# A change to a kernel

A Trainium2 kernel in Tile for eight cores. Each change is traced through the code before it is run; then its result is given, and at the end why.

## The inputs

From the reference program:

~~~python
kernel_name = 'mk_decoder_postln_d1_seqx_r8_268561'
~~~

The reference program's inputs, by name, type and shape, before any split over the cores:

~~~text
x: bfloat16 [16, 128, 256]
ctx_2048: bfloat16 [16, 128, 256]
L0_attn_Wq: bfloat16 [256, 256]
L0_attn_bq: bfloat16 [256]
L0_attn_Wk: bfloat16 [64, 256]
L0_attn_bk: bfloat16 [64]
L0_attn_Wv: bfloat16 [64, 256]
L0_attn_bv: bfloat16 [64]
L0_attn_Wo: bfloat16 [256, 256]
L0_attn_bo: bfloat16 [256]
L0_attn_q_gain: bfloat16 [16]
L0_xattn_time_decay: bfloat16 [256]
L0_xattn_time_first: bfloat16 [256]
L0_ffn_up_weight: bfloat16 [1024, 256]
L0_ffn_down_weight: bfloat16 [256, 1024]
L0_ffn_up_scale: bfloat16 [1024]
L0_ffn_down_scale: bfloat16 [256]
L0_ffn_output_scale: bfloat16 [1]
~~~

## The kernel

This version passes the check below. Lines that stand in the diff are not repeated here, as marked.

~~~python
import numpy as np
import ml_dtypes
from concourse import mybir
BF = mybir.dt.bfloat16
F32 = mybir.dt.float32
ALU = mybir.AluOpType
ACTF = mybir.ActivationFunctionType
AX = mybir.AxisListType
BIG = -1.0e30
NEG = -1.0e38
def input_shard_spec():
    s = ("core_a", "core_b", "hbm")
    return {"x": (s, None, None), "ctx_2048": (s, None, None)}
def _consts():
    bf = ml_dtypes.bfloat16
    p = np.arange(128)
    inv = 1.0 / 10000.0 ** (np.arange(0, 16, 2, dtype=np.float32) / 16)
    fr = np.outer(p.astype(np.float32), inv).astype(np.float32)
    cos, sin = np.cos(fr), np.sin(fr)
    rope = np.zeros((128, 2, 20, 16), np.float32)
    rope[:, 0, :, :8] = cos[:, None]
    rope[:, 0, :, 8:] = cos[:, None]
    rope[:, 1, :, :8] = sin[:, None]
# ... lines 24 to 56 stand in the diff
        xt = cp.tile([128, 2, 256], BF, name="xt")
        ct = cp.tile([128, 2, 256], BF, name="ct")
        wq = cp.tile([128, 2, 256], BF, name="wq")
        wkv = cp.tile([128, 256], BF, name="wkv")
        wo = cp.tile([128, 2, 256], BF, name="wo")
# ... lines 62 to 137 stand in the diff
            V.scalar_tensor_tensor(out=rr[:, b, 0:16], in0=rr[:, b, 0:16], scalar=0.25, in1=gain[:],
                                   op0=ALU.mult, op1=ALU.mult)
        for b in range(2):
            t1 = wk.tile([128, 20, 16], BF, name="t1")
            t2 = wk.tile([128, 20, 16], BF, name="t2")
            V.tensor_mul(out=t1[:], in0=qkb[b][:], in1=rope[:, 0])
            G.tensor_mul(out=t2[:, :, 0:8], in0=qkb[b][:, :, 8:16], in1=rope[:, 1, :, 0:8])
# ... lines 145 to 314 stand in the diff
            xT2 = wk.tile([128, 2, 128], BF, name="xT2")
            V.tensor_copy(out=xT2[:], in_=pt[:])
            hd = wk.tile([128, 8, 128], BF, name="hd")
            for hh in range(2):
                ph = ps.tile([128, 4, 128], F32, tag=("sc", "st")[hh], name="ph")
                for i in range(4):
# ... lines 321 to 345 stand in the diff
~~~

## The check

Each version is built for the chip and then run in the instruction-level simulator with its race detector on. The run must end, and the outputs must be finite and agree with the reference within bounds. A version can fail by a data race, a semaphore race, a deadlock, NaN or inf, wrong values, a read of memory that it has not written, or a refusal by the build. The simulator fills memory that was never written with NaN and refuses most reads of bytes that still belong to an earlier tile. Tile gives a tile its slot at its first write; tiles of one tag take their slots in the order in which the code first writes them, while other ready work may be reordered; a deadlock over slots is found when the kernel is built.

## Change 1, to the kernel above

~~~diff
--- before.py
+++ after.py
@@ -24,33 +24,33 @@
     rope[:, 1, :, 8:] = -sin[:, None]
     ident = np.eye(128, dtype=np.float32)
     r = np.arange(64)
-    q = np.arange(128)
-    qa = (q[None] == r[:, None]).astype(np.float32)
-    qb = (q[None] == 64 + r[:, None]).astype(np.float32)
-    qb[63] = (q < 64)
-    ka = np.where(q[None] > r[:, None], BIG, 0.0)
-    kb = np.where(q[None] > 64 + r[:, None], BIG, 0.0)
-    kb[63] = BIG
-    tail = np.zeros((64, 2, 8, 128), np.float32)
-    tail[:, 0, :4] = qa[:, None]
-    tail[:, 1, :4] = qb[:, None]
-    tail[:, 0, 4:] = ka[:, None]
-    tail[:, 1, 4:] = kb[:, None]
-    sel = np.zeros((4, 4, 128), np.float32)
-    for g in range(4):
-        sel[g, g] = 1.0
+    tail = np.zeros((128, 1088), np.float32)
+    for blk in range(8):
+        if blk < 4:
+            c = ((p[:, None] % 64) == r[None]).astype(np.float32)
+        else:
+            c = np.where((p[:, None] % 64) > r[None], BIG, 0.0)
+        tail[:, blk * 128 + 64:blk * 128 + 128] = c
+    sel = np.zeros((128, 12, 128), np.float32)
+    for pp in range(2):
+        for gp in range(2):
+            sel[pp * 4 + 2 * gp, pp * 2 + gp, 0:64] = 1.0
+            sel[pp * 4 + 2 * gp + 1, pp * 2 + gp, 64:128] = 1.0
+        for g in range(4):
+            sel[pp * 4 + g, 4 + pp * 4 + g, :] = 1.0
     return {
+        "ident": ident.astype(bf),
         "rope": rope.reshape(128, 640).astype(bf),
-        "ident": ident.astype(bf),
-        "tail": tail.reshape(64, 2048).astype(bf),
-        "sel": sel.reshape(4, 512).astype(bf),
+        "tail": tail.astype(bf),
+        "sel": sel.reshape(128, 1536).astype(bf),
     }
 def kernel(tc, ins, outs):
     nc = tc.nc
     out = outs[0]
-    x, ctx = ins["x"], ins["ctx_2048"]
     cst = {k: nc.inline_tensor(v, name="c_" + k) for k, v in _consts().items()}
     V, S, G, T = nc.vector, nc.scalar, nc.gpsimd, nc.tensor
+    ld, la, lg = nc.sync.dma_start, nc.scalar.dma_start, nc.gpsimd.dma_start
+    inp = {k: v[:] for k, v in ins.items()}
     with tc.sbuf_pool(name="cp", bufs=1) as cp, tc.sbuf_pool(name="wk", bufs=2) as wk, \
             tc.psum_pool(name="ps", bufs=2) as ps:
         ident = cp.tile([128, 128], BF, name="ident")
@@ -62,76 +62,89 @@
         up = cp.tile([128, 8, 256], BF, name="up")
         dn = cp.tile([128, 2, 1024], BF, name="dn")
         rope = cp.tile([128, 2, 20, 16], BF, name="rope")
-        sel = cp.tile([4, 4, 128], BF, name="sel")
-        brow = cp.tile([1, 384], BF, name="brow")
-        borow = cp.tile([1, 256], BF, name="borow")
-        rows = cp.tile([12, 128], BF, name="rows")
+        sel = cp.tile([128, 12, 128], BF, name="sel")
+        brow = cp.tile([128, 640], BF, name="brow")
+        rows = cp.tile([4, 128], BF, name="rows")
         gain = cp.tile([128, 16], BF, name="gain")
+        usb = cp.tile([128, 1024], BF, name="usb")
         dsb = cp.tile([128, 256], BF, name="dsb")
         osb = cp.tile([128, 1], BF, name="osb")
-        qk = [[cp.tile([128, 8, 128], BF, name=f"qk{b}{h}") for h in range(2)] for b in range(2)]
-        nc.sync.dma_start(out=ident[:], in_=cst["ident"][:])
-        nc.sync.dma_start(out=xt[:], in_=x[:].rearrange("b p d -> p b d"))
-        nc.scalar.dma_start(out=wq[:], in_=ins["L0_attn_Wq"][:].rearrange("(t p) d -> p t d", p=128))
-        nc.scalar.dma_start(out=wkv[0:64, :], in_=ins["L0_attn_Wk"][:, :])
-        nc.scalar.dma_start(out=wkv[64:128, :], in_=ins["L0_attn_Wv"][:, :])
-        nc.sync.dma_start(out=brow[:, 0:256], in_=ins["L0_attn_bq"][:].unsqueeze(0))
-        nc.sync.dma_start(out=brow[:, 256:320], in_=ins["L0_attn_bk"][:].unsqueeze(0))
-        nc.sync.dma_start(out=brow[:, 320:384], in_=ins["L0_attn_bv"][:].unsqueeze(0))
-        nc.sync.dma_start(out=rope[:].rearrange("p a h d -> p (a h d)"), in_=cst["rope"][:])
-        nc.scalar.dma_start(out=gain[:], in_=ins["L0_attn_q_gain"][:].partition_broadcast(128))
-        for b in range(2):
-            for h in range(2):
-                nc.sync.dma_start(out=qk[b][h][64:128].rearrange("p a k -> p (a k)"),
-                                  in_=cst["tail"][:, h * 1024:(h + 1) * 1024])
-        nc.sync.dma_start(out=sel[:].rearrange("p a k -> p (a k)"), in_=cst["sel"][:])
-        nc.sync.dma_start(out=ct[:], in_=ctx[:].rearrange("b p d -> p b d"))
-        nc.sync.dma_start(out=wo[:], in_=ins["L0_attn_Wo"][:].rearrange("(t p) d -> p t d", p=128))
-        nc.sync.dma_start(out=borow[:], in_=ins["L0_attn_bo"][:].unsqueeze(0))
-        nc.sync.dma_start(out=rows[0:2, :], in_=ins["L0_xattn_time_decay"][:].rearrange("(a p) -> a p", p=128))
-        nc.sync.dma_start(out=rows[2:4, :], in_=ins["L0_xattn_time_first"][:].rearrange("(a p) -> a p", p=128))
-        nc.sync.dma_start(out=rows[4:12, :], in_=ins["L0_ffn_up_scale"][:].rearrange("(a p) -> a p", p=128))
-        nc.sync.dma_start(out=up[:], in_=ins["L0_ffn_up_weight"][:].rearrange("(t p) d -> p t d", p=128))
-        nc.sync.dma_start(out=dn[:], in_=ins["L0_ffn_down_weight"][:].rearrange("(t p) d -> p t d", p=128))
-        nc.sync.dma_start(out=dsb[:], in_=ins["L0_ffn_down_scale"][:].partition_broadcast(128))
-        nc.sync.dma_start(out=osb[:], in_=ins["L0_ffn_output_scale"][:].partition_broadcast(128))
-        ones = cp.tile([1, 128], BF, name="ones")
+        tk = [cp.tile([128, 1088], BF, name=f"tk{b}") for b in range(2)]
+        G.memset(brow[:], 0.0)
+        ld(out=xt[:], in_=inp["x"].rearrange("b p d -> p b d"))
+        la(out=wq[:], in_=inp["L0_attn_Wq"].rearrange("(t p) d -> p t d", p=128))
+        ld(out=ident[:], in_=cst["ident"][:])
+        la(out=wkv[0:64, :], in_=inp["L0_attn_Wk"])
+        ld(out=wkv[64:128, :], in_=inp["L0_attn_Wv"])
+        lg(out=brow[0:1, 0:256], in_=inp["L0_attn_bq"].unsqueeze(0))
+        lg(out=brow[0:1, 256:320], in_=inp["L0_attn_bk"].unsqueeze(0))
+        lg(out=brow[0:1, 320:384], in_=inp["L0_attn_bv"].unsqueeze(0))
+        ld(out=rope[:].rearrange("p a h d -> p (a h d)"), in_=cst["rope"][:])
+        ld(out=gain[:], in_=inp["L0_attn_q_gain"].partition_broadcast(128))
+        for b in range(2):
+            ld(out=tk[b][:], in_=cst["tail"][:])
+        ld(out=sel[:].rearrange("p a k -> p (a k)"), in_=cst["sel"][:])
+        ld(out=up[:], in_=inp["L0_ffn_up_weight"].rearrange("(t p) d -> p t d", p=128))
+        lg(out=brow[0:1, 384:640], in_=inp["L0_attn_bo"].unsqueeze(0))
+        ld(out=wo[:], in_=inp["L0_attn_Wo"].rearrange("(t p) d -> p t d", p=128))
+        ld(out=dn[:], in_=inp["L0_ffn_down_weight"].rearrange("(t p) d -> p t d", p=128))
+        ld(out=ct[:], in_=inp["ctx_2048"].rearrange("b p d -> p b d"))
+        ld(out=rows[0:2, :], in_=inp["L0_xattn_time_decay"].rearrange("(a p) -> a p", p=128))
+        ld(out=rows[2:4, :], in_=inp["L0_xattn_time_first"].rearrange("(a p) -> a p", p=128))
+        ld(out=usb[:], in_=inp["L0_ffn_up_scale"].partition_broadcast(128))
+        ld(out=dsb[:], in_=inp["L0_ffn_down_scale"].partition_broadcast(128))
+        ld(out=osb[:], in_=inp["L0_ffn_output_scale"].partition_broadcast(128))
+        ones = cp.tile([128, 128], BF, name="ones")
         V.memset(ones[:], 1.0)
         mhalf = cp.tile([128, 1], F32, name="mhalf")
-        G.memset(mhalf[:], -0.5)
+        V.memset(mhalf[:], -0.5)
         epsq = cp.tile([128, 1], F32, name="epsq")
         V.memset(epsq[:], 1.1920929e-07)
-        tk = [cp.tile([128, 576], BF, name=f"tk{b}") for b in range(2)]
-        for b in range(2):
-            G.memset(tk[b][:], 0.0)
-        xT = [cp.tile([128, 2, 128], BF, name=f"xT{b}") for b in range(2)]
+        nm = [cp.tile([128, 2, 128], BF, name=f"nm{b}") for b in range(2)]
+        ka = [cp.tile([128, 4, 64], BF, name=f"ka{b}") for b in range(2)]
+        kb = [cp.tile([128, 4, 128], BF, name=f"kb{b}") for b in range(2)]
+        va = [cp.tile([128, 2, 2, 17], BF, name=f"va{b}") for b in range(2)]
+        vb = [cp.tile([128, 4, 17], BF, name=f"vb{b}") for b in range(2)]
+        for b in range(2):
+            V.memset(nm[b][:], 0.0)
+            V.memset(kb[b][64:128, :, 0:64], 0.0)
+            V.memset(va[b][:], 0.0)
+            V.memset(va[b][0:64, :, 0, 16:17], 1.0)
+            V.memset(va[b][64:128, :, 1, 16:17], 1.0)
+            V.memset(vb[b][:, :, 16:17], 1.0)
+        xT = [cp.tile([128, 2, 192], BF, name=f"xT{b}") for b in range(2)]
+        wT = cp.tile([128, 2, 384], BF, name="wT")
         for b in range(2):
             pt = ps.tile([128, 2, 128], BF, tag="tp", name="pt")
             for t in range(2):
                 T.transpose(pt[:, t, :], xt[:, b, t * 128:(t + 1) * 128], ident[:])
-            V.tensor_copy(out=xT[b][:], in_=pt[:])
-        wT = cp.tile([128, 2, 384], BF, name="wT")
+            V.tensor_copy(out=xT[b][:, :, 64:192], in_=pt[:])
+            V.tensor_copy(out=xT[b][:, :, 0:64], in_=pt[:, :, 0:64])
         for t in range(2):
-            pt = ps.tile([128, 384], BF, tag="tp", name="pt")
+            pt = ps.tile([128, 384], BF, tag=("sc", "st")[t], name="pt")
             for e in range(2):
                 T.transpose(pt[:, e * 128:(e + 1) * 128], wq[:, e, t * 128:(t + 1) * 128], ident[:])
             T.transpose(pt[:, 256:384], wkv[:, t * 128:(t + 1) * 128], ident[:])
             S.copy(out=wT[:, t, :], in_=pt[:])
-        v1 = [cp.tile([128, 4, 17], BF, name=f"v1{b}") for b in range(2)]
         qkb = [cp.tile([128, 20, 16], BF, name=f"qkb{b}") for b in range(2)]
         rr = cp.tile([128, 2, 20], F32, name="rr")
         ss = cp.tile([128, 2, 20], F32, name="ss")
         for b in range(2):
-            pq = ps.tile([128, 384], F32, tag="acc", name="pq")
-            T.matmul(pq[:], lhsT=xT[b][:, 0, :], rhs=wT[:, 0, :], start=True, stop=False)
-            T.matmul(pq[:], lhsT=xT[b][:, 1, :], rhs=wT[:, 1, :], start=False, stop=False)
-            T.matmul(pq[:], lhsT=ones[:], rhs=brow[:], start=False, stop=True)
+            pq = ps.tile([128, 448], F32, tag="acc", name="pq")
+            T.matmul(pq[:, 0:384], lhsT=xT[b][:, 0, 64:192], rhs=wT[:, 0, :], start=True, stop=False)
+            T.matmul(pq[:, 0:384], lhsT=xT[b][:, 1, 64:192], rhs=wT[:, 1, :], start=False, stop=False)
+            T.matmul(pq[:, 0:384], lhsT=ones[:], rhs=brow[:, 0:384], start=False, stop=False)
+            for t in range(2):
+                T.matmul(pq[:, 384:448], lhsT=xT[b][:, t, 0:128], rhs=wT[:, t, 320:384], start=False, stop=False)
+            T.matmul(pq[:, 384:448], lhsT=ones[:], rhs=brow[:, 320:384], start=False, stop=True)
             sq = wk.tile([128, 320], F32, name="sq")
             S.activation(out=sq[:], in_=pq[:, 0:320], func=ACTF.Square)
             V.tensor_copy(out=qkb[b][:].rearrange("p h d -> p (h d)"), in_=pq[:, 0:320])
-            V.memset(v1[b][:, :, 16:17], 1.0)
-            V.tensor_copy(out=v1[b][:, :, 0:16], in_=pq[:, 320:384].rearrange("p (g d) -> p g d", d=16))
             V.tensor_reduce(out=ss[:, b, :], in_=sq[:].rearrange("p (h d) -> p h d", d=16), axis=AX.X, op=ALU.add)
+            S.copy(out=vb[b][:, :, 0:16], in_=pq[:, 320:384].rearrange("p (g d) -> p g d", d=16))
+            for i in range(2):
+                S.copy(out=va[b][i * 64:(i + 1) * 64, :, i, 0:16],
+                       in_=pq[i * 64:(i + 1) * 64, 384:448].rearrange("p (a i d) -> p a i d", i=2, d=16)[:, :, i, :])
         S.activation(out=rr[:], in_=ss[:], func=ACTF.Sqrt, bias=epsq[:], scale=1.0 / 16)
         V.reciprocal(out=rr[:], in_=rr[:])
         for b in range(2):
@@ -145,170 +158,211 @@
             G.tensor_mul(out=t2[:, :, 8:16], in0=qkb[b][:, :, 0:8], in1=rope[:, 1, :, 8:16])
             V.tensor_add(out=t1[:], in0=t1[:], in1=t2[:])
             V.tensor_mul(
-                out=tk[b][:, 0:256].rearrange("p (j g d) -> p g j d", j=4, g=4),
+                out=tk[b][:, 0:512].rearrange("p (j x) -> p j x", j=4)[:, :, 0:64]
+                    .rearrange("p j (g d) -> p g j d", g=4),
                 in0=t1[:, 0:16, :].rearrange("p (g j) d -> p g j d", g=4),
                 in1=rr[:, b, 0:16].rearrange("p (g j) -> p g j", g=4).unsqueeze(3).to_broadcast([128, 4, 4, 16]))
             V.tensor_mul(
-                out=tk[b][:, 256:576].rearrange("p (g x) -> p g x", x=80)[:, :, 0:16],
+                out=tk[b][:, 512:1088].rearrange("p (g x) -> p g x", x=144)[:, :, 0:16],
                 in0=t1[:, 16:20, :],
                 in1=rr[:, b, 16:20].unsqueeze(2).to_broadcast([128, 4, 16]))
-        for b in range(2):
-            pt = ps.tile([64, 8, 128], BF, tag="tp", name="pt")
+        qT = [cp.tile([128, 2, 4, 64], BF, name=f"qT{b}") for b in range(2)]
+        for b in range(2):
+            pt = ps.tile([128, 8, 128], BF, tag="tp", name="pt")
             for blk in range(8):
-                T.transpose(pt[:, blk, :], tk[b][:, blk * 64:(blk + 1) * 64], ident[:])
-            V.tensor_copy(out=qk[b][0][0:64], in_=pt[:])
-            S.copy(out=qk[b][1][0:64], in_=pt[:])
-        ctT = [cp.tile([128, 2, 128], BF, name=f"ctT{b}") for b in range(2)]
-        for b in range(2):
-            pt = ps.tile([128, 2, 128], BF, tag="tp", name="pt")
-            for t in range(2):
-                T.transpose(pt[:, t, :], ct[:, b, t * 128:(t + 1) * 128], ident[:])
-            S.copy(out=ctT[b][:], in_=pt[:])
-        cols = cp.tile([128, 12], F32, name="cols")
-        pt = ps.tile([128, 12], BF, tag="tp", name="pt")
-        T.transpose(pt[:], rows[:], ident[0:12, 0:12])
-        S.copy(out=cols[:], in_=pt[:])
-        edec = cp.tile([128, 2], F32, name="edec")
-        S.activation(out=edec[:], in_=cols[:, 0:2], func=ACTF.Exp)
-        cc = cp.tile([128, 2], F32, name="cc")
-        V.tensor_sub(out=cc[:], in0=edec[:], in1=cols[:, 2:4])
-        wneg = cp.tile([128, 2, 128], F32, name="wneg")
-        G.memset(wneg[:], 0.0)
-        for t in range(2):
-            G.tensor_scalar(out=wneg[:, t, :], in0=wneg[:, t, :], scalar1=edec[:, t:t + 1], scalar2=-1.0,
-                            op0=ALU.add, op1=ALU.mult)
-            G.memset(wneg[:, t, 127:128], NEG)
-        woT = cp.tile([128, 2, 256], BF, name="woT")
-        for t in range(2):
-            pt = ps.tile([128, 256], BF, tag="tp", name="pt")
-            for e in range(2):
-                T.transpose(pt[:, e * 128:(e + 1) * 128], wo[:, e, t * 128:(t + 1) * 128], ident[:])
-            S.copy(out=woT[:, t, :], in_=pt[:])
+                T.transpose(pt[:, blk, :], tk[b][:, blk * 128:(blk + 1) * 128], ident[:])
+            S.copy(out=qT[b][:].rearrange("p c j q -> p j c q"), in_=pt[:, 0:4, :].rearrange("p j (c q) -> p j c q", c=2))
+            V.tensor_copy(out=ka[b][:], in_=pt[:, 4:8, 0:64])
+            V.tensor_copy(out=kb[b][:, :, 64:128], in_=pt[:, 4:8, 64:128])
+            S.copy(out=kb[b][0:64, :, 0:64], in_=pt[0:64, 4:8, 0:64])
         def layernorm(src, dst):
             st = wk.tile([128, 6], F32, tag="st6", name="st")
             mv = wk.tile([128, 2], F32, tag="mv", name="mv")
-            rs = wk.tile([128, 1], F32, tag="rs", name="rs")
+            rs = wk.tile([128, 2], F32, tag="rs", name="rs")
             V.bn_stats(out=st[:], in_=src)
             V.bn_aggr(out=mv[:], in_=st[:])
-            G.tensor_scalar_add(out=rs[:], in0=mv[:, 1:2], scalar1=1e-5)
-            G.tensor_tensor(out=rs[:], in0=rs[:], in1=mhalf[:], op=ALU.pow)
-            V.tensor_scalar(out=dst, in0=src, scalar1=mv[:, 0:1], scalar2=rs[:], op0=ALU.subtract, op1=ALU.mult)
+            V.tensor_scalar_add(out=rs[:, 0:1], in0=mv[:, 1:2], scalar1=1e-5)
+            G.tensor_tensor(out=rs[:, 0:1], in0=rs[:, 0:1], in1=mhalf[:], op=ALU.pow)
+            G.tensor_scalar(out=rs[:, 1:2], in0=mv[:, 0:1], scalar1=rs[:, 0:1], scalar2=-1.0,
+                            op0=ALU.mult, op1=ALU.mult)
+            S.activation(out=dst, in_=src, func=ACTF.Identity, scale=rs[:, 0:1], bias=rs[:, 1:2])
         x1 = [cp.tile([128, 256], BF, name=f"x1{b}") for b in range(2)]
-        for b in range(2):
-            qa, qb = qk[b]
-            po = ps.tile([128, 4, 4, 17], F32, tag="acc", name="po")
-            for j in range(4):
-                psc = ps.tile([128, 4, 128], F32, tag="sc", name="psc")
-                T.matmul(psc[:, :, 0:64], lhsT=qa[:, j, :], rhs=qa[:, 4:8, 0:64], start=True, stop=True)
-                T.matmul(psc[:, :, 64:128], lhsT=qb[:, j, :], rhs=qb[:, 4:8, 64:128], start=True, stop=True)
-                nm = wk.tile([128, 4], BF, name="nm")
-                V.tensor_reduce(out=nm[:], in_=psc[:], axis=AX.X, op=ALU.max, negate=True)
-                pm = ps.tile([4, 128], BF, tag="tp", name="pm")
-                T.transpose(pm[:], nm[:], ident[:])
-                mt = wk.tile([4, 128], BF, name="mt")
+        woT = cp.tile([128, 2, 256], BF, name="woT")
+        def scores(b):
+            pa_ = ps.tile([128, 2, 4, 64], F32, tag="sc", name="pa_")
+            for p in range(2):
+                T.matmul(pa_[:, p], lhsT=qT[b][:, 0, 2 * p:2 * p + 2, :], rhs=ka[b][:], start=True, stop=True)
+            V.tensor_reduce(out=nm[b][:, 0, 0:8].rearrange("p (a g) -> p a g", a=2), in_=pa_[:], axis=AX.X,
+                            op=ALU.max, negate=True)
+            for p in range(2):
+                pb_ = ps.tile([128, 4, 128], F32, tag="sc", name="pb_")
+                T.matmul(pb_[:], lhsT=qT[b][:, 1, 2 * p:2 * p + 2, :], rhs=kb[b][:], start=True, stop=True)
+                V.tensor_reduce(out=nm[b][:, 1, 4 * p:4 * p + 4], in_=pb_[:], axis=AX.X, op=ALU.max, negate=True)
+        def softmax_av(b):
+            mts = []
+            for h in range(2):
+                pm = ps.tile([128, 128], BF, tag="tp", name="pm")
+                T.transpose(pm[:], nm[b][:, h, :], ident[:])
+                mt = wk.tile([128, 128], BF, tag=f"mt{h}", name="mt")
                 V.tensor_copy(out=mt[:], in_=pm[:])
-                pst = ps.tile([128, 4, 128], F32, tag="st", name="pst")
-                first = True
-                for g in range(4):
-                    T.matmul(pst[:, g, 0:64], lhsT=qa[:, 4 + g, :], rhs=qa[:, j, 0:64], start=first, stop=False)
-                    first = False
-                    T.matmul(pst[:, g, 64:128], lhsT=qb[:, 4 + g, :], rhs=qb[:, j, 64:128], start=False, stop=False)
-                for g in range(4):
-                    T.matmul(pst[:, g, :], lhsT=sel[:, g, :], rhs=mt[:], start=False, stop=(g == 3))
-                pe = wk.tile([128, 4, 128], BF, name="pe")
+                mts.append(mt)
+            po = ps.tile([128, 2, 2, 4, 17], F32, tag="acc", name="po")
+            pst = ps.tile([128, 2, 4, 64], F32, tag="st", name="pst")
+            for gp in range(2):
+                T.matmul(pst[:, gp], lhsT=ka[b][:, 2 * gp:2 * gp + 2, :], rhs=qT[b][:, 0],
+                         start=(gp == 0), stop=False)
+            for gp in range(2):
+                for p in range(2):
+                    T.matmul(pst[:, gp, 2 * p:2 * p + 2, :], lhsT=sel[:, p * 2 + gp, :], rhs=mts[0][:],
+                             start=False, stop=(gp == 1 and p == 1))
+            pe = wk.tile([128, 2, 4, 64], BF, tag="pea", name="pe")
+            S.activation(out=pe[:], in_=pst[:], func=ACTF.Exp)
+            for gp in range(2):
+                for p in range(2):
+                    T.matmul(po[:, 0, p, 2 * gp:2 * gp + 2, :], lhsT=pe[:, gp, 2 * p:2 * p + 2, :],
+                             rhs=va[b][:, gp], start=True, stop=True)
+            for gp in range(2):
+                pst = ps.tile([128, 2, 4, 64], F32, tag="st", name="pst")
+                for i in range(2):
+                    T.matmul(pst[:, i], lhsT=kb[b][:, 2 * gp + i, :], rhs=qT[b][:, 1],
+                             start=(i == 0), stop=False)
+                for i in range(2):
+                    for p in range(2):
+                        T.matmul(pst[:, i, 2 * p:2 * p + 2, :], lhsT=sel[:, 4 + p * 4 + 2 * gp + i, :], rhs=mts[1][:],
+                                 start=False, stop=(i == 1 and p == 1))
+                pe = wk.tile([128, 2, 4, 64], BF, tag="peb", name="pe")
                 S.activation(out=pe[:], in_=pst[:], func=ACTF.Exp)
-                for g in range(4):
-                    T.matmul(po[:, g, j, :], lhsT=pe[:, g, :], rhs=v1[b][:, g, :], start=True, stop=True)
-            rec = wk.tile([128, 4, 4], F32, name="rec")
-            V.reciprocal(out=rec[:], in_=po[:, :, :, 16])
-            on = wk.tile([128, 16, 16], BF, name="on")
-            V.tensor_mul(out=on[:], in0=po[:].rearrange("p g j d -> p (g j) d")[:, :, 0:16],
-                         in1=rec[:].rearrange("p g j -> p (g j)").unsqueeze(2).to_broadcast([128, 16, 16]))
+                for i in range(2):
+                    for p in range(2):
+                        T.matmul(po[:, 1, p, 2 * gp + i, :], lhsT=pe[:, i, 2 * p:2 * p + 2, :],
+                                 rhs=vb[b][:, 2 * gp + i, :], start=True, stop=True)
+            pov = po[:].rearrange("q c p g d -> q (c p g) d")
+            rec = wk.tile([128, 16], F32, name="rec")
+            V.reciprocal(out=rec[:], in_=pov[:, :, 16])
+            on = wk.tile([128, 2, 128], BF, name="on")
+            V.tensor_mul(out=on[:].rearrange("q c (h d) -> q (c h) d", d=16), in0=pov[:, :, 0:16],
+                         in1=rec[:].unsqueeze(2).to_broadcast([128, 16, 16]))
             pt = ps.tile([128, 2, 128], BF, tag="tp", name="pt")
-            for t in range(2):
-                T.transpose(pt[:, t, :], on[:].rearrange("p h d -> p (h d)")[:, t * 128:(t + 1) * 128], ident[:])
+            for c in range(2):
+                T.transpose(pt[:, :, c * 64:(c + 1) * 64], on[:, c, :], ident[:])
             oT = wk.tile([128, 2, 128], BF, name="oT")
             S.copy(out=oT[:], in_=pt[:])
             pa = ps.tile([128, 256], F32, tag="acc", name="pa")
             T.matmul(pa[:], lhsT=ident[:], rhs=xt[:, b, :], start=True, stop=False)
-            T.matmul(pa[:], lhsT=ones[:], rhs=borow[:], start=False, stop=False)
+            T.matmul(pa[:], lhsT=ones[:], rhs=brow[:, 384:640], start=False, stop=False)
             T.matmul(pa[:], lhsT=oT[:, 0, :], rhs=woT[:, 0, :], start=False, stop=False)
             T.matmul(pa[:], lhsT=oT[:, 1, :], rhs=woT[:, 1, :], start=False, stop=True)
             layernorm(pa[:], x1[b][:])
         upT = cp.tile([128, 2, 8, 128], BF, name="upT")
-        for t in range(2):
-            for hh in range(2):
-                pt = ps.tile([128, 4, 128], BF, tag="tp", name="pt")
-                for i in range(4):
-                    T.transpose(pt[:, i, :], up[:, hh * 4 + i, t * 128:(t + 1) * 128], ident[:])
-                S.activation(out=upT[:, t, hh * 4:hh * 4 + 4, :], in_=pt[:], func=ACTF.Sign)
+        dnT = cp.tile([128, 8, 256], BF, name="dnT")
         dsc = cp.tile([128, 256], BF, name="dsc")
-        G.tensor_mul(out=dsc[:], in0=dsb[:], in1=osb[:].to_broadcast([128, 256]))
-        dnT = cp.tile([128, 8, 256], BF, name="dnT")
-        for hh in range(4):
-            pt = ps.tile([128, 2, 256], BF, tag="tp", name="pt")
-            for i in range(2):
+        def prep_up():
+            for t in range(2):
+                for hh in range(2):
+                    pt = ps.tile([128, 4, 128], BF, tag="tp", name="pt")
+                    for i in range(4):
+                        T.transpose(pt[:, i, :], up[:, hh * 4 + i, t * 128:(t + 1) * 128], ident[:])
+                    sl = upT[:, t, hh * 4:hh * 4 + 4, :]
+                    S.activation(out=sl, in_=pt[:], func=ACTF.Sign)
+                    G.tensor_mul(out=sl, in0=sl, in1=usb[:, hh * 512:hh * 512 + 512].rearrange("p (a b) -> p a b", a=4))
+        def prep_dn():
+            G.tensor_mul(out=dsc[:], in0=dsb[:], in1=osb[:].to_broadcast([128, 256]))
+            for hh in range(4):
+                pt = ps.tile([128, 2, 256], BF, tag="tp", name="pt")
+                for i in range(2):
+                    for t in range(2):
+                        h = hh * 2 + i
+                        T.transpose(pt[:, i, t * 128:(t + 1) * 128], dn[:, t, h * 128:(h + 1) * 128], ident[:])
+                sl = dnT[:, hh * 2:hh * 2 + 2, :]
+                S.activation(out=sl, in_=pt[:], func=ACTF.Sign)
+                G.tensor_mul(out=sl, in0=sl, in1=dsc[:].unsqueeze(1).to_broadcast([128, 2, 256]))
+        ctT = [cp.tile([128, 2, 128], BF, name=f"ctT{b}") for b in range(2)]
+        cols = cp.tile([128, 4], F32, name="cols")
+        edec = cp.tile([128, 2], F32, name="edec")
+        ccp = cp.tile([128, 2], F32, name="ccp")
+        wneg = cp.tile([128, 2, 128], F32, name="wneg")
+        def prep_wkv():
+            for b in range(2):
+                pt = ps.tile([128, 2, 128], BF, tag="tp", name="pt")
                 for t in range(2):
-                    h = hh * 2 + i
-                    T.transpose(pt[:, i, t * 128:(t + 1) * 128], dn[:, t, h * 128:(h + 1) * 128], ident[:])
-            S.activation(out=dnT[:, hh * 2:hh * 2 + 2, :], in_=pt[:], func=ACTF.Sign)
-            G.tensor_mul(out=dnT[:, hh * 2:hh * 2 + 2, :], in0=dnT[:, hh * 2:hh * 2 + 2, :],
-                         in1=dsc[:].unsqueeze(1).to_broadcast([128, 2, 256]))
+                    T.transpose(pt[:, t, :], ct[:, b, t * 128:(t + 1) * 128], ident[:])
+                S.copy(out=ctT[b][:], in_=pt[:])
+            pt = ps.tile([128, 4], BF, tag="tp", name="pt")
+            T.transpose(pt[:], rows[:], ident[0:4, 0:4])
+            S.copy(out=cols[:], in_=pt[:])
+            S.activation(out=edec[:], in_=cols[:, 0:2], func=ACTF.Exp)
+            G.tensor_sub(out=ccp[:], in0=edec[:], in1=cols[:, 2:4])
+            G.memset(wneg[:], 0.0)
+            for t in range(2):
+                G.tensor_scalar(out=wneg[:, t, :], in0=wneg[:, t, :], scalar1=edec[:, t:t + 1], scalar2=-1.0,
+                                op0=ALU.add, op1=ALU.mult)
+                G.memset(wneg[:, t, 127:128], NEG)
+        def prep_wo():
+            wop = cp.tile([128, 2, 2, 128], BF, name="wop")
+            for e in range(2):
+                for a in range(2):
+                    G.tensor_copy(out=wop[:, e, :, a * 64:a * 64 + 64].rearrange("p x (g d) -> p x g d", g=4),
+                                  in_=wo[:, e, :].rearrange("p (g a x d) -> p a x g d", g=4, a=2, x=2)[:, a])
+            for jj in range(2):
+                pt = ps.tile([128, 256], BF, tag="tp", name="pt")
+                for e in range(2):
+                    T.transpose(pt[:, e * 128:(e + 1) * 128], wop[:, e, jj, :], ident[:])
+                S.copy(out=woT[:, jj, :], in_=pt[:])
         x2 = [cp.tile([128, 256], BF, name=f"x2{b}") for b in range(2)]
         z = [cp.tile([128, 257], F32, name=f"z{b}") for b in range(2)]
-        aa = [cp.tile([128, 257], F32, name=f"aa{b}") for b in range(2)]
-        bb = [cp.tile([128, 257], F32, name=f"bb{b}") for b in range(2)]
+        ab = [cp.tile([128, 2, 258], BF, name=f"ab{b}") for b in range(2)]
         for b in range(2):
             G.memset(z[b][:, 0:1], NEG)
-            G.memset(aa[b][:, 0:1], 0.0)
-            G.memset(bb[b][:, 0:1], 0.0)
-        for b in range(2):
+            G.memset(ab[b][:, :, 0:2], 0.0)
+        def wkv_layer(b):
             vT = ctT[b][:].rearrange("p t s -> p (t s)")
-            pt = ps.tile([128, 2, 128], BF, tag="tp", name="pt")
-            for t in range(2):
-                T.transpose(pt[:, t, :], x1[b][:, t * 128:(t + 1) * 128], ident[:])
-            kT = wk.tile([128, 256], BF, name="kT")
-            S.copy(out=kT[:], in_=pt[:].rearrange("p t s -> p (t s)"))
-            V.tensor_tensor_scan(out=z[b][:, 1:257], data0=kT[:], data1=wneg[:].rearrange("p t s -> p (t s)"),
+            pt = ps.tile([128, 256], BF, tag="tp", name="pt")
+            for t in range(2):
+                T.transpose(pt[:, t * 128:(t + 1) * 128], x1[b][:, t * 128:(t + 1) * 128], ident[:])
+            V.tensor_tensor_scan(out=z[b][:, 1:257], data0=pt[:], data1=wneg[:].rearrange("p t s -> p (t s)"),
                                  initial=NEG, op0=ALU.max, op1=ALU.add)
             d1 = wk.tile([128, 256], F32, name="d1")
-            V.tensor_sub(out=d1[:], in0=z[b][:, 0:256], in1=kT[:])
-            ar = wk.tile([128, 4, 256], F32, name="ar")
-            V.tensor_scalar(out=ar[:, 0, :], in0=d1[:], scalar1=0.0, scalar2=None, op0=ALU.min)
-            V.tensor_scalar(out=ar[:, 1, :], in0=d1[:], scalar1=0.0, scalar2=None, op0=ALU.max)
+            V.tensor_sub(out=d1[:], in0=z[b][:, 0:256], in1=pt[:])
+            m1 = wk.tile([128, 2, 256], F32, name="m1")
+            m2 = wk.tile([128, 2, 256], F32, name="m2")
+            V.tensor_scalar_min(out=m1[:, 0, :], in0=d1[:], scalar1=0.0)
+            V.tensor_scalar(out=m1[:, 1, :], in0=d1[:], scalar1=0.0, scalar2=-1.0, op0=ALU.max, op1=ALU.mult)
+            ex = wk.tile([128, 2, 256], BF, name="ex")
+            ey = wk.tile([128, 2, 256], BF, name="ey")
+            S.activation(out=ex[:], in_=m1[:], func=ACTF.Exp)
             for t in range(2):
                 sl = slice(t * 128, (t + 1) * 128)
-                G.tensor_scalar(out=ar[:, 2, sl], in0=d1[:, sl], scalar1=cc[:, t:t + 1], scalar2=0.0,
+                V.tensor_scalar(out=m2[:, 0, sl], in0=d1[:, sl], scalar1=ccp[:, t:t + 1], scalar2=0.0,
                                 op0=ALU.add, op1=ALU.min)
-                G.tensor_scalar(out=ar[:, 3, sl], in0=d1[:, sl], scalar1=cc[:, t:t + 1], scalar2=0.0,
+                V.tensor_scalar(out=m2[:, 1, sl], in0=d1[:, sl], scalar1=ccp[:, t:t + 1], scalar2=0.0,
                                 op0=ALU.add, op1=ALU.max)
-            ex = wk.tile([128, 4, 256], BF, name="ex")
-            for i in range(4):
-                S.activation(out=ex[:, i, :], in_=ar[:, i, :], func=ACTF.Exp, scale=(1.0, -1.0)[i % 2])
-            ev = wk.tile([128, 2, 256], BF, name="ev")
-            V.tensor_mul(out=ev[:, 0, :], in0=ex[:, 1, :], in1=vT)
-            V.tensor_tensor_scan(out=bb[b][:, 1:257], data0=ex[:, 0, :], data1=ex[:, 1, :], initial=0.0,
+            S.activation(out=ey[:, 0, :], in_=m2[:, 0, :], func=ACTF.Exp)
+            S.activation(out=ey[:, 1, :], in_=m2[:, 1, :], func=ACTF.Exp, scale=-1.0)
+            ev = wk.tile([128, 256], BF, name="ev")
+            V.tensor_mul(out=ev[:], in0=ex[:, 1, :], in1=vT)
+            V.tensor_tensor_scan(out=ab[b][:, 0, 2:258], data0=ex[:, 0, :], data1=ex[:, 1, :], initial=0.0,
                                  op0=ALU.mult, op1=ALU.add)
-            V.tensor_tensor_scan(out=aa[b][:, 1:257], data0=ex[:, 0, :], data1=ev[:, 0, :], initial=0.0,
+            V.tensor_tensor_scan(out=ab[b][:, 1, 2:258], data0=ex[:, 0, :], data1=ev[:], initial=0.0,
                                  op0=ALU.mult, op1=ALU.add)
-            G.tensor_mul(out=ev[:, 1, :], in0=ex[:, 3, :], in1=vT)
-            den = wk.tile([128, 256], F32, name="den")
-            num = wk.tile([128, 256], F32, name="num")
-            V.tensor_mul(out=den[:], in0=ex[:, 2, :], in1=bb[b][:, 0:256])
-            V.tensor_add(out=den[:], in0=den[:], in1=ex[:, 3, :])
-            V.reciprocal(out=den[:], in_=den[:])
-            G.tensor_mul(out=num[:], in0=ex[:, 2, :], in1=aa[b][:, 0:256])
-            G.tensor_add(out=num[:], in0=num[:], in1=ev[:, 1, :])
+            ew = wk.tile([128, 256], BF, name="ew")
+            V.tensor_mul(out=ew[:], in0=ey[:, 1, :], in1=vT)
+            nd = wk.tile([128, 2, 256], BF, name="nd")
+            V.tensor_mul(out=nd[:], in0=ab[b][:, :, 1:257], in1=ey[:, 0, :].unsqueeze(1).to_broadcast([128, 2, 256]))
+            V.tensor_add(out=nd[:, 0, :], in0=nd[:, 0, :], in1=ey[:, 1, :])
+            V.tensor_add(out=nd[:, 1, :], in0=nd[:, 1, :], in1=ew[:])
+            rc = wk.tile([128, 256], F32, name="rc")
+            V.reciprocal(out=rc[:], in_=nd[:, 0, :])
             y = wk.tile([128, 256], BF, name="y")
-            V.tensor_mul(out=y[:], in0=num[:], in1=den[:])
+            V.tensor_mul(out=y[:], in0=nd[:, 1, :], in1=rc[:])
             pa = ps.tile([128, 256], F32, tag="acc", name="pa")
             T.matmul(pa[:], lhsT=ident[:], rhs=x1[b][:], start=True, stop=False)
             for t in range(2):
                 T.matmul(pa[:, t * 128:(t + 1) * 128], lhsT=y[:, t * 128:(t + 1) * 128], rhs=ident[:],
                          start=False, stop=(t == 1))
             layernorm(pa[:], x2[b][:])
-        mine = cp.tile([128, 2, 256], BF, name="mine")
-        for b in range(2):
+        mine = [cp.tile([128, 256], BF, name=f"mine{b}") for b in range(2)]
+        every = [cp.tile([128, 8, 256], BF, name=f"every{b}") for b in range(2)]
+        def ffn_layer(b):
             pt = ps.tile([128, 2, 128], BF, tag="tp", name="pt")
             for t in range(2):
                 T.transpose(pt[:, t, :], x2[b][:, t * 128:(t + 1) * 128], ident[:])
@@ -321,25 +375,36 @@
                     h = hh * 4 + i
                     T.matmul(ph[:, i, :], lhsT=upT[:, 0, h, :], rhs=xT2[:, 0, :], start=True, stop=False)
                     T.matmul(ph[:, i, :], lhsT=upT[:, 1, h, :], rhs=xT2[:, 1, :], start=False, stop=True)
-                for i in range(4):
-                    h = hh * 4 + i
-                    if hh == 0:
-                        V.tensor_scalar(out=hd[:, h, :], in0=ph[:, i, :], scalar1=cols[:, 4 + h:5 + h], scalar2=0.0,
-                                        op0=ALU.mult, op1=ALU.max)
-                    else:
-                        S.activation(out=hd[:, h, :], in_=ph[:, i, :], func=ACTF.Relu, scale=cols[:, 4 + h:5 + h])
+                if hh == 0:
+                    V.tensor_scalar_max(out=hd[:, 0:4, :], in0=ph[:], scalar1=0.0)
+                else:
+                    S.activation(out=hd[:, 4:8, :], in_=ph[:], func=ACTF.Relu)
             pa = ps.tile([128, 256], F32, tag="acc", name="pa")
             T.matmul(pa[:], lhsT=ident[:], rhs=x2[b][:], start=True, stop=False)
             for h in range(8):
                 T.matmul(pa[:], lhsT=hd[:, h, :], rhs=dnT[:, h, :], start=False, stop=(h == 7))
-            layernorm(pa[:], mine[:, b, :])
-        every = cp.tile([128, 8, 512], BF, name="every")
-        with tc.collective(replica_groups=[list(range(8))], shared_outs=[every[:]], sems=1) as cc_:
-            (recv,) = cc_.sems
-            inc = cc_.remote_dma_broadcast_einops(every[:], mine[:].rearrange("p b d -> p (b d)"), remote_sem=recv,
-                                                  repeat="R p f -> S p R f")
-            cc_.wait_inc(recv, inc, acquire=[every[:]])
-        for r in range(8):
-            (nc.sync if r % 2 else nc.scalar).dma_start(
-                out=out[2 * r:2 * r + 2].rearrange("b p d -> p b d"),
-                in_=every[:, r, :].rearrange("p (b d) -> p b d", b=2))
+            layernorm(pa[:], mine[b][:])
+        scores(0)
+        prep_wo()
+        softmax_av(0)
+        prep_up()
+        scores(1)
+        prep_wkv()
+        softmax_av(1)
+        wkv_layer(0)
+        prep_dn()
+        wkv_layer(1)
+        ffn_layer(0)
+        ffn_layer(1)
+        with tc.collective(replica_groups=[list(range(8))], shared_outs=[every[0][:], every[1][:]], sems=2) as cc_:
+            incs = []
+            for b in range(2):
+                incs.append(cc_.remote_dma_broadcast_einops(every[b][:], mine[b][:], remote_sem=cc_.sems[b],
+                                                            repeat="R p f -> S p R f"))
+            for b in range(2):
+                cc_.wait_inc(cc_.sems[b], incs[b], acquire=[every[b][:]])
+        for b in range(2):
+            for h in range(2):
+                (nc.sync, nc.scalar)[h].dma_start(
+                    out=out[:].rearrange("(r b) p d -> b p r d", b=2)[b, :, 4 * h:4 * h + 4, :],
+                    in_=every[b][:, 4 * h:4 * h + 4, :])
~~~

### Trace

1. Hunk by hunk.
 - Constants: `tail` becomes (128,1088), `sel` (128,12,128).
 - Tiles: `sel`, `brow`, `rows`, `usb`, `tk` are resized; loads move to queues `ld`, `la`, `lg`.
 - New tiles: `nm`, `ka`, `kb`, `va`, `vb`; `xT` grows to 192 columns. The `wT` staging uses tags sc/st, and `pq` is [128,448].
 - Attention is split into query chunks of 64 (`qT`, `scores`, `softmax_av`).
 - `layernorm` ends on ScalarE. `prep_*` become functions.
 - The wkv scans write bf16 `ab`; `up_scale` moves into `upT`.
 - Gather: two tiles, two semaphores, four output DMAs.

2. Do the PSUM shapes fit? `pq` is 448*4 = 1792 B. `pt` [128,8,128] bf16 is 2048 B. `pa_`, `pb_` and `pst` are 2048 B each, and `po` is 272*4 = 1088 B. Tags tp, sc, st, acc times two slots make 8 banks, exactly PSUM. SBUF growth is a few KiB on a small total.

3. `brow`: `G.memset(brow[:], 0.0)` covers 128 rows, then four DMAs fill row 0 at 0:256, 256:320, 320:384 and 384:640. With `ones` [128,128], K=128 sums row 0 plus 127 zero rows, so the bias is exact. No byte is unwritten.

4. `xT`: columns 64:192 hold tokens 0..127 and columns 0:64 hold tokens 0..63. `lhsT=xT[b][:, t, 0:128]` therefore gives tokens 0..63 twice. Does `pq[:, 384:448]` accumulate properly with no start? The first matmul, `start=True`, clears the written bits of the whole bank (the Trainium skill, PSUM page). Only 0:384 is then set, so t=0 overwrites, and t=1 and the bias add.

5. `va`: for i=0, rows 0:64 take g = 2a+0 into `[:, :, 0, 0:16]`; for i=1, rows 64:128 take g = 2a+1. `V.memset(va[b][:], 0.0)` zeroes the other blocks, and ones go to column 16 of the matching block. This is block diagonal over (g in pair, key). `vb` gets 16 V columns and a one. All columns are written.

6. `tk` layout. Query block j occupies j*128..+64 as (g d); the tail is at +64. Key g is at 512+144g = 512+128g+16g: g=0 at 512, g=2 at 800 = block 6 offset 32, g=3 at 944 = block 7 offset 48. So each key sits in its own block at the slot of its g, with zeros from the `tail` load elsewhere. Columns 1024:1088 are never transposed. The product with the q block selects group g only.

7. Mask. The query tail row r is 1 where p%64 == r; the key tail is BIG where p%64 > r. In chunk 0, key s > q gives BIG. In chunk 1, keys 64..127 use the same rule. Keys 0..63 must be unmasked: `V.memset(kb[b][64:128, :, 0:64], 0.0)` supplies zeros, and the S.copy fills rows 0:64. Could BIG yield NaN in the transpose? -1e30 is finite.

8. `qT` [128,c,j,64] is filled from pt[:, 0:4] through matching permutations. In `scores`, M is (a,q) with j = 2p+a and N is (g,key). Chunk 0, p=0 writes floats 0:256 and p=1 writes 256:512, both `start=True`. The second clears bits but not finished data, so nothing is lost. The maxima land at nm[:,0,4p+g], and chunk 1 at nm[:,1,4p+g]. Columns 8..127 stay 0 from the memset.

9. `softmax_av`: `pm` rows n = 4p+g, columns (a,q). `sel[:, p*2+gp, 0:64]` picks n=4p+2gp and 64:128 picks 4p+2gp+1, matching `ka[b][:, 2*gp:2*gp+2, :]` as (g,key). For gp=1,p=1: rows 6 and 7 of slot 3, correct. Chunk B uses slots 4+4p+g, last 11, within 12. In chunk 0's `pst`, only gp=0 starts; gp=1 finds bits clear and overwrites; the sel matmuls add to set bits.

10. Are the operand shapes legal? `pst[:, gp, 2*p:2*p+2, :]` is [128,2,64] against `mts[0][:]` [128,128]; `T.transpose(pt[:, :, c*64:(c+1)*64], on[:, c, :], ident[:])` writes [128,2,64] from 128 columns. Counts agree (128 each), and all moving sizes are at most 512. Runs of 64 bf16 on 4-byte boundaries meet the paired-write condition of the Trainium skill's PSUM page. Whether the builder compares ranks is not on the page; this remains a risk.

11. `po` [aq,c,p,g,17]: chunk 0 writes `2*gp:2*gp+2` with [128,2,17] from va, chunk 1 writes single g. All 16 head slots are written per row pair. Each group is one complete matmul, so the repeated starts cost nothing.

12. Output projection. `oT[(p g d), a, token]` has head 4g+2p+a. `wop` takes (g a x d) with head 4g+2a+x and places it at slot x, rows (a g d). So woT slot jj equals the query's a, and the rows match. `prep_wo()` is traced before `softmax_av(0)` reads `woT`.

13. `layernorm`: rs0 = (var+eps)^-0.5, rs1 = mean*rs0*-1, Identity gives x*rs0 - mean*rs0. GpSimd touches only SBUF here. PSUM is read by VectorE and ScalarE, which Tile orders per bank.

14. wkv. `pt` is the single PSUM input of the scan and of the subtraction. ex = exp(min(d,0)), exp(-max(d,0)). ey = exp(min(d+c,0)), exp(-max(d+c,0)). The scans write 2:258 and the reads take 1:257, with columns 0:2 zeroed: a shift by one, as before. At t=128, d is about -1e38, so ex0 and ey0 are 0, a clean reset, and ey1 = 1, so the denominator is nonzero. bf16 `ab` and `nd` add rounding of under a percent, which a later layernorm absorbs in part. The Trainium skill does not name a refusal of a bf16 scan output.

15. FFN: `usb[:, hh*512:...]` indexes hidden units in the order of upT. relu((s*sign)x) equals relu(s*(sign x)), the old form, for any sign of s. `rows` is now 4 rows, transposed by `ident[0:4, 0:4]`, and `cols[:, 4+h]` is no longer read anywhere.

16. Slots: could tags cross? `pm` h=0 and h=1 are each freed by their V copy; `pst` is freed by exp; `po` is freed by `on` before `pa` needs more than the two acc slots. sc in `scores` is used three times, each freed by a reduce. No tile waits on a later one of its own tag.

17. Collective: each `every[b]` has its own semaphore, its own increment value and its own acquire. The two broadcasts share neither counter nor bytes, so neither can satisfy the other's wait. Output DMAs read `every[b]` after acquire; out rows 2r+b match source r, and h=0,1 cover r 0..7.

18. Weighing: index algebra, zero padding and the written bits all close. The riskiest new access is the startless accumulation into `pq[:, 384:448]` and `pst[:, 1]`, closed by the earlier `start=True` in the same bank. What remains is mixed-rank operands, bf16 scan outputs and precision. The forecast is a pass.

Verdict before the run: it passes the check (chance of passing: 77 in 100).

### Result

The version passed the check.

## Why change 1 passed

A near version produced NaN or inf:

~~~text
concourse.bass_interp.WorkerFailure: Worker process crashed during simulation: 1 (exit code 1), 2 (exit code 1), 3 (exit code 1), 4 (exit code 1), 5 (exit code 1), 6 (exit code 1), 7 (exit code 1), 8 (exit code 1)
Worker 1 raised bass_rust.NonfiniteError: dt.float32@d1_529_set:[[256, 128], [1, 256]]_acted has 256 nonfinite elements, 0.78125%
(The other workers' errors are in this exception's `raised`, and on stderr.)
~~~

From that version to this one (the hunks that bear on the fault; 2 others are left out):

~~~diff
--- before.py
+++ after.py
@@ -326,13 +324,19 @@
             d1 = wk.tile([128, 256], F32, name="d1")
             V.tensor_sub(out=d1[:], in0=z[b][:, 0:256], in1=pt[:])
+            m1 = wk.tile([128, 2, 256], F32, name="m1")
+            m2 = wk.tile([128, 2, 256], F32, name="m2")
+            V.tensor_scalar_min(out=m1[:, 0, :], in0=d1[:], scalar1=0.0)
+            V.tensor_scalar(out=m1[:, 1, :], in0=d1[:], scalar1=0.0, scalar2=-1.0, op0=ALU.max, op1=ALU.mult)
             ex = wk.tile([128, 2, 256], BF, name="ex")
             ey = wk.tile([128, 2, 256], BF, name="ey")
-            S.activation(out=ex[:, 1, :], in_=d1[:], func=ACTF.Exp, scale=-1.0)
-            S.activation(out=ex[:, 0, :], in_=d1[:], func=ACTF.Exp)
+            S.activation(out=ex[:], in_=m1[:], func=ACTF.Exp)
             for t in range(2):
                 sl = slice(t * 128, (t + 1) * 128)
-                S.activation(out=ey[:, 0, sl], in_=d1[:, sl], func=ACTF.Exp, bias=ccp[:, t:t + 1])
-                S.activation(out=ey[:, 1, sl], in_=d1[:, sl], func=ACTF.Exp, scale=-1.0, bias=ccn[:, t:t + 1])
-            V.tensor_scalar_min(out=ex[:], in0=ex[:], scalar1=1.0)
+                V.tensor_scalar(out=m2[:, 0, sl], in0=d1[:, sl], scalar1=ccp[:, t:t + 1], scalar2=0.0,
+                                op0=ALU.add, op1=ALU.min)
+                V.tensor_scalar(out=m2[:, 1, sl], in0=d1[:, sl], scalar1=ccp[:, t:t + 1], scalar2=0.0,
+                                op0=ALU.add, op1=ALU.max)
+            S.activation(out=ey[:, 0, :], in_=m2[:, 0, :], func=ACTF.Exp)
+            S.activation(out=ey[:, 1, :], in_=m2[:, 1, :], func=ACTF.Exp, scale=-1.0)
             ev = wk.tile([128, 256], BF, name="ev")
             V.tensor_mul(out=ev[:], in0=ex[:, 1, :], in1=vT)
@@ -341,11 +345,10 @@
             V.tensor_tensor_scan(out=ab[b][:, 1, 2:258], data0=ex[:, 0, :], data1=ev[:], initial=0.0,
                                  op0=ALU.mult, op1=ALU.add)
-            e2 = wk.tile([128, 2, 256], BF, name="e2")
-            V.tensor_scalar_min(out=ey[:, 0, :], in0=ey[:, 0, :], scalar1=1.0)
-            V.tensor_scalar_min(out=e2[:, 0, :], in0=ey[:, 1, :], scalar1=1.0)
-            V.tensor_mul(out=e2[:, 1, :], in0=e2[:, 0, :], in1=vT)
+            ew = wk.tile([128, 256], BF, name="ew")
+            V.tensor_mul(out=ew[:], in0=ey[:, 1, :], in1=vT)
             nd = wk.tile([128, 2, 256], BF, name="nd")
             V.tensor_mul(out=nd[:], in0=ab[b][:, :, 1:257], in1=ey[:, 0, :].unsqueeze(1).to_broadcast([128, 2, 256]))
-            V.tensor_add(out=nd[:], in0=nd[:], in1=e2[:])
+            V.tensor_add(out=nd[:, 0, :], in0=nd[:, 0, :], in1=ey[:, 1, :])
+            V.tensor_add(out=nd[:, 1, :], in0=nd[:, 1, :], in1=ew[:])
             rc = wk.tile([128, 256], F32, name="rc")
             V.reciprocal(out=rc[:], in_=nd[:, 0, :])
~~~

The near version broke at the exponent in `wkv_layer`. `G.memset(z[b][:, 0:1], NEG)` and `G.memset(wneg[:, t, 127:128], NEG)` put about -1e38 into `z` at columns 0 and 128, so `d1` is about -1e38 there.

The near version evaluated `S.activation(out=ex[:, 1, :], in_=d1[:], func=ACTF.Exp, scale=-1.0)`, which is exp(+1e38), inf. The message names `d1` over a 256-wide pattern, `_acted`, with 256 nonfinite elements. Two columns times 128 partitions is 256, and 256 of 32768 is 0.78125%. The full 256 width fits this instruction, not the 128-wide `ey` slices.

Its later `V.tensor_scalar_min(out=ex[:], in0=ex[:], scalar1=1.0)` would have clamped the value to 1, but the message shows that the simulator already refuses the nonfinite activation result.

This version bounds the argument first: `op0=ALU.max, op1=ALU.mult` with -1.0 makes `m1[:, 1, :]` at most 0, `tensor_scalar_min` does so for `m1[:, 0, :]`, and `m2` is held by `ALU.min` or by `ALU.max` under `scale=-1.0`. Every Exp in this layer then gets an argument of 0 or less and stays in 0 to 1. The kernel before the change clamped in `ar` likewise. The rule comes from the code's arithmetic and the message.

On a chip. No chip run of this version is shown, and a pass in the simulator leaves that open.

The trace in hindsight. The forecast was right. Step 14 decided it: it wrote the exponentials in clamped form, followed the reset at t=128 and found `ey1` = 1 there. It did not ask whether an unclamped sign would overflow, nor name column 0, and step 18 ranked the startless accumulation as the main risk instead. One slip stands in step 1, without effect on the verdict: it lists `usb` among the resized tiles, but the kernel before the change has no `usb`, so the tile is new. The run settles the doubts of steps 10 and 14: the build accepts [128,2,64] against [128,128] and bf16 scan outputs, and the precision stays within bounds. Those closings had rested on a guess about the builder and on a rounding estimate without a computation.

To carry over. Where a sentinel such as -1e38 feeds an Exp, check each sign and scale for an argument that cannot overflow (here, one clamped to 0 or less before the activation), at every column the sentinel reaches; where the argument would be about +1e38, a clamp after the Exp leaves an inf intermediate that this check refuses.
